# A change to a kernel

A Trainium2 kernel in raw Bass. Each change is traced through the code before it is run; then its result is given, and at the end why.

## The inputs

From the reference program:

~~~python
kernel_name = 'mk_rec_standalone_d1_rec_r8_f6aee1'
~~~

The reference program's inputs, by name, type and shape:

~~~text
r_items: int32 [1024, 50]
r_inputs: int32 [1024, 50]
r_alias_inputs: int32 [1024, 50]
L0_rec_item_features: float32 [12501, 128]
L0_rec_adj_row: int32 [150000]
L0_rec_adj_col: int32 [150000]
L0_rec_adj_val: float32 [150000]
L0_rec_emb: float32 [12501, 128]
L0_rec_w_1: float32 [256, 128]
L0_rec_w_2: float32 [128, 1]
L0_rec_glu1_w: float32 [128, 128]
L0_rec_glu1_b: float32 [128]
L0_rec_glu2_w: float32 [128, 128]
~~~

## The kernel

This version passes the check below. Parts that the changes do not touch are left out, as marked.

~~~python
from contextlib import ExitStack
import numpy as np
import concourse.bass as bass
from concourse import mybir
F32 = mybir.dt.float32
BF16 = mybir.dt.bfloat16
F16 = mybir.dt.float16
I32 = mybir.dt.int32
ALU = mybir.AluOpType
ACT = mybir.ActivationFunctionType
AX = mybir.AxisListType
P = 128
N, D = 12501, 128
E = 150000
EP = 125
EC = E // EP
R = 256
NB = -(-N // R)
NBLK = NB * R // P
FULL, LAST = N // P, N % P
BG = 7
CHUNKS = [240] * 5
assert sum(CHUNKS) == EC and NB % BG == 0
W = 4
RING = 4
PW = 4
PR = 4
AHEAD = 3
ROUND = W * RING
PTURN = PW * PR
K = len(CHUNKS)
assert all(EP * c % P for c in CHUNKS)
TG = [-(-EP * c // P) for c in CHUNKS]
CAPS = [-(-(t + NB - 1) // ROUND) * ROUND for t in TG]
CMAX, CAPMAX = max(CHUNKS), max(CAPS)
TILES = sum(CAPS)
TPAD = TILES + ROUND
TILE0 = [sum(CAPS[:k]) for k in range(K + 1)]
TG0 = [sum(TG[:k]) for k in range(K + 1)]
COL0 = [sum(CHUNKS[:k]) for k in range(K + 1)]
GR = 16
TURN = 16
MIX = 20
KEEP = 4
GROUPS = [-(-t // W) for t in TG]
SLOT0 = [sum(GROUPS[:k]) % GR for k in range(K)]
QUADS = [c // W for c in CAPS]
MID = CAPMAX // 2
LO = 11
COLBITS = 14
QT = -(-CAPMAX // P)
B, L = 1024, 50
ST = B // P
OBW = 512
OB = -(-N // OBW)
OG = 5
SG = 4
SGS = [(l, min(SG, L - l)) for l in range(0, L, SG)]
NG = len(SGS)
GL = 10
PIECES = 7
TR = NBLK // SG
RB = 7
RA = 10 * RB
W_K, EPS = 12.0, 1e-12
assert (NBLK - RA) % RB == 0
assert OB <= 2 * NG and OB == 5 * OG and NBLK % PIECES == 0 and ST % 2 == 0
def build(nc, x, out):
    ctx = ExitStack()
    with ctx:
        def sb(name, shape, dt):
            return ctx.enter_context(nc.sbuf_tensor(name, shape, dt))
        def sem(name):
            return ctx.enter_context(nc.semaphore(name))
        WORDS = 46176
        arena = sb("arena", [P, WORDS], F32)
        top = [0]
        def view(words, shape, dt, at=None, parts=P):
            start = top[0] if at is None else at
            if at is None:
                top[0] += words
            assert start + words <= WORDS, (start, words)
            v = arena[0:parts, start:start + words]
            if dt is not F32:
                v = v.bitcast(dt)
            names = " ".join("abcd"[:len(shape)])
            sizes = {"abcd"[n]: s for n, s in enumerate(shape)}
            if len(shape) > 1:
                v = v.rearrange(f"p ({names}) -> p {names}", **sizes)
            return v
        ACCW = NBLK * D
        acc = view(ACCW, [ACCW], F32)[:, 0:NBLK * D]
        low = top[0]
        rows = view(CMAX, [CMAX], I32)
        cols = view(CMAX, [CMAX], I32)
        vals = view(CMAX, [CMAX], F32)
        CPAD = CMAX + AHEAD * PW
        v1, v2, v3, tf, t0, t1, pk = (view(CPAD, [CPAD], F32 if n < 4 else I32) for n in range(7))
        lo, hi, qf = (view(CPAD // 2, [CPAD], dt) for dt in (F16, F16, BF16))
        r1 = view(CMAX, [CMAX], F32)
        binb = view(CMAX // 2, [CMAX], BF16)
        vb = view(CMAX // 2, [CMAX], BF16)
        oh = view(CMAX * NB // 2, [NB * CMAX], BF16)
        cnt_at = top[0]
        seen = view(CMAX * NB // 2, [NB * CMAX], F16, at=cnt_at)
        picked = view(BG * CMAX, [BG, CMAX], F32, at=cnt_at + CMAX * NB // 2)
        oht = view(PR * PW * CAPMAX // 2, [PR, PW, CAPMAX], BF16)
        ohq = view(PR * PW * P // 2, [PR, P, PW], BF16)
        ohi = view(PR * PW * 2 * P // 2, [PR, 2 * P, PW], F16)
        ohv = view(PR * PW * 3 * P // 2, [PR, 3 * P, PW], BF16)
        slot_f = view(CAPMAX, [CAPMAX], F32, at=cnt_at)
        slot_i = view(CAPMAX, [CAPMAX], I32, at=cnt_at + CAPMAX)
# ... lines 113 to 147 left out
        beta = view(L, [L], F32)
        assert max(top[0], layers) <= WORDS
        tiles_i = sb("tiles_i", [P, NB], I32)
        tiles_f = sb("tiles_f", [P, NB], F32)
# ... lines 152 to 169 left out
        ss, root, rsc = sb("ss", [P, 2], F32), sb("root", [P, 2], F32), sb("rsc", [P, 2], F32)
        iota_q = sb("iota_q", [P, P, PW], BF16)
        ident_b = sb("ident_b", [P, P], BF16)
        iota_t = sb("iota_t", [P, CAPMAX], BF16)
# ... lines 174 to 179 left out
        def bank(name):
            return ctx.enter_context(nc.psum_tensor(name, [P, 512], F32))
        ps_idx, ps_val = bank("ps_idx"), bank("ps_val")
        ps_rank = [bank("ps_rank0"), bank("ps_rank1")]
        ps_app = [ctx.enter_context(nc.psum_tensor(f"ps_app{n}", [P, W, R], F32)) for n in range(2)]
# ... lines 185 to 197 left out
        s_rank = sem("ranks_made")
        s_q = sem("places_onehot")
        s_pd = sem("perm_onehots")
        s_pa = sem("perm_values")
        s_pp = sem("perm_values_pool")
        s_pm = sem("perm_matmuls")
        s_pz = sem("perm_banks_done")
# ... lines 205 to 267 left out
        h1 = nc.dram_tensor("h1_rows", [NBLK * P, D], F32, kind="Internal").ap()
        comb = nc.dram_tensor("combined_rows", [NBLK * P, D], F32, kind="Internal").ap()
# ... lines 270 to 275 left out
        def wait(eng, s, value):
            if not isinstance(value, int) or value > 0:
                eng.wait_ge(s, value)
        def session_steps(eng, step):
            step(0, 0, False, None)
            step(1, 1, True, None)
            with eng.Fori(0, (ST - 2) // 2) as i:
                step(2 * i + 2, 0, True, (i, 0))
                step(2 * i + 3, 1, True, (i, 1))
            step(ST, 0, True, (ST // 2 - 1, 0))
            step(ST + 1, 1, False, (ST // 2 - 1, 1))
        def score_blocks(g):
            return range(max(0, 2 * g - 2), min(2 * g, OB))
        def score_block(c, j):
            i, par = c
            n = OB * par + j
            return n % 2, OB * i + n // 2 + 1, j * OBW, min(OBW, N - j * OBW)
        def evacuate_scores(eng, mine, c, j):
# ... lines 294 to 305 left out
            else:
                ins = eng.tensor_scalar(dst, ps_score[b][:, 0:w], scale, None, ALU.mult)
            ins.then_inc(s_scev[b], 1)
        units = [c // PW for c in CHUNKS]
        phases = QUADS + [TILES // W]
        mm_base = [sum(phases[:n]) for n in range(K + 2)]
        unit_base = [sum(units[:n]) for n in range(K + 1)]
        pass_quads = [sum((QUADS * 2)[:n]) for n in range(2 * K + 1)]
        g_before, g_free = [], []
        g_count, g_last = [0] * GR, [0] * GR
        for n in range(2 * K):
            k = n % K
            g_before.append(list(g_count))
            g_free.append([])
            for g in range(GROUPS[k]):
                s = (SLOT0[k] + g) % GR
                g_free[n].append(g_last[s])
                q = min((W * g + W - 1 + NB - 1) // W, QUADS[k] - 1) if g < GROUPS[k] - 1 else QUADS[k] - 1
                g_last[s] = pass_quads[n] + q + 1
                g_count[s] += 16 * min(W, TG[k] - W * g)
        block = ctx.enter_context(nc.Block())
        def loop(eng, count, body, start=0):
            if count > start:
                with eng.Fori(start, count) as i:
                    body(i)
        def merged(eng, k, apply_turn, perm_turn, finish, rank_first, rank_rest):
            rounds = min(TG[k] // W // TURN, CHUNKS[k + 1] // PW // MIX) if k + 1 < K else TG[k] // W // TURN
            def one(i):
                for h in range(TURN):
                    apply_turn(k, i * TURN, h)
                    if k + 1 < K:
                        for u in range(h * MIX // TURN, (h + 1) * MIX // TURN):
                            perm_turn(k + 1, i * MIX, u)
            loop(eng, rounds - 1, one)
            one(rounds - 1)
            if k + 1 < K:
                for u in range(rounds * MIX, CHUNKS[k + 1] // PW):
                    perm_turn(k + 1, 0, u)
                finish(k + 1)
            for q in range(rounds * TURN, QUADS[k]):
                if q == QUADS[k] - KEEP and k + 2 < K:
                    rank_first(k + 2)
# ... lines 348 to 351 left out
        def _(sp):
            def load_edges(k):
                c, at = CHUNKS[k], slice(COL0[k], COL0[k + 1])
                wait(sp, s_prep, k)
                for dst, src, s in ((rows, "row", s_rows), (cols, "col", s_cols), (vals, "val", s_vals)):
                    sp.dma_start(dst[0:EP, 0:c], x[src].rearrange("(p j) -> p j", p=EP)[:, at]).then_inc(s, 16)
            load_edges(0)
            for t, src in ((w1a, x["w1"][0:P, :]), (w1b, x["w1"][P:2 * P, :]), (g1, x["g1"]), (g2, x["g2"]),
# ... lines 360 to 364 left out
            def load_table(dst, src, s, k):
                v = dst.rearrange("p (b d) -> p b d", d=D)
                w = NBLK // PIECES
                for q in range(PIECES):
                    b = slice(q * w, min(q * w + w, FULL))
                    sp.wait_ge(s_mm, mm_base[k] + RING * q + 1)
                    sp.dma_start(v[:, b, :], src[b.start * P:b.stop * P, :].rearrange("(b p) d -> p b d",
                                                                                      p=P)).then_inc(s, 16)
                sp.dma_start(v[0:LAST, FULL, :], src[FULL * P:N, :]).then_inc(s, 16)
# ... lines 374 to 376 left out
                sp.dma_start(dst, x[src].rearrange("(t p) l -> p t l", p=P)).then_inc(s_ids, 16)
            sp.wait_ge(s_h1, 1)
            sp.dma_start(h1.rearrange("(b p) d -> p b d", p=P),
                         acc.rearrange("p (b d) -> p b d", d=D)).then_inc(s_h1w, 16)
            sp.wait_ge(s_h1w, 16)
            sp.wait_ge(s_total, 1)
            load_table(acc, x["feat"], s_feat, K)
            comb_v = comb.rearrange("(b p) d -> p b d", p=P)
            for q in range(PIECES):
                w = NBLK // PIECES
                sp.wait_ge(s_comb, q + 1)
                sp.dma_start(comb_v[:, q * w:q * w + w, :],
                             acc[:, q * w * D:(q + 1) * w * D].rearrange("p (b d) -> p b d", d=D)).then_inc(s_combw, 16)
            sp.sem_inc(s_free, 2)
            def store_scores(c):
                i, par = c
                for q in range(OB // OG):
                    m = OG * par + q
                    j = q * OG + OG - 1
                    n = OB * par + j
                    sp.wait_ge(s_scev[0], OB * i + n // 2 + 2)
                    sp.sem_inc(s_staged, 1)
                    sp.wait_ge(s_scev[1], OB * i + (n + 1) // 2 + 1)
                    sp.sem_inc(s_staged, 1)
                    w = min(OG * OBW, N - q * OG * OBW)
                    sp.dma_start(out[bass.ds((2 * i + par) * P, P), q * OG * OBW:q * OG * OBW + w],
                                 stage[:, m % 2, 0:w]).then_inc(s_out[m % 2], 16)
                    sp.wait_ge(s_out[m % 2], 16 * (OG * i + m // 2 + 1))
                    sp.sem_inc(s_free, 1)
            with sp.Fori(0, ST // 2) as i:
                store_scores((i, 0))
                store_scores((i, 1))
        @block.gpsimd
        def _(pool):
            kw = dict(allow_small_or_imprecise_dtypes=True)
            pool.iota(iota_q[:], [[1, P], [0, PW]], base=0, channel_multiplier=0, **kw).then_inc(s_const, 1)
            pool.iota(iota_t[:], [[1, CAPMAX]], base=-MID, channel_multiplier=0, **kw).then_inc(s_const, 1)
            pool.iota(iota_r[:], [[1, R]], base=0, channel_multiplier=0, **kw).then_inc(s_const, 1)
            pool.iota(iota_tq[:], [[P, QT]], base=0, channel_multiplier=1, **kw).then_inc(s_const, 1)
            pool.memset(ones_f[:], 1.0).then_inc(s_cz, 1)
            pool.memset(zero_b[:], 0.0).then_inc(s_cz, 1)
            pool.memset(ident[:], 0.0).then_inc(s_cz, 1)
            pool.wait_ge(s_cz, 3)
            pool.affine_select(out=ident[:], in_=ident[:], compare_op=ALU.not_equal, fill=1.0,
                               base=0, pattern=[[-1, P]], channel_multiplier=1).then_inc(s_const, 1)
            pool.affine_select(out=below[:], in_=ones_f[:], compare_op=ALU.is_ge, fill=0.0,
                               base=-1, pattern=[[1, P]], channel_multiplier=-1).then_inc(s_const, 1)
            pool.memset(tab[:], 0).then_inc(s_const, 1)
            pool.memset(tab_s[:], 0).then_inc(s_const, 1)
            for v in (colf, row_s, val_s, acc):
                pool.memset(v, 0.0).then_inc(s_clear, 1)
            def perm_turn(i, h):
                e, at = slice(0, EP), bass.ds(i * PTURN + h * PW, PW)
                pool.wait_ge(s_q, i * PR + h + 1)
                pool.tensor_tensor(ohv[e, h, 0:P, :], ohq[e, h], v1[e, at].unsqueeze(1).to_broadcast([EP, P, PW]),
                                   ALU.mult).then_inc(s_pp, 1)
            loop(pool, CHUNKS[0] // PTURN, lambda i: [perm_turn(i, h) for h in range(PR)])
            for n in range(2 * K):
                k = n % K
                table = x["emb"] if n < K else h1
                if n < K:
                    pool.wait_ge(s_idx, k + 1)
                if n == K:
                    pool.wait_ge(s_h1w, 16)
                for t in range(TG[k]):
                    g, slot = t // W, (SLOT0[k] + t // W) % GR
                    if t % W == 0:
                        wait(pool, s_mm, g_free[n][g])
                    at = (slot * W + t % W) * D
                    pool.indirect_dma_start(
                        out=gath[:, at:at + D], out_offset=None, in_=table[:, :],
                        in_offset=bass.IndirectOffsetOnAxis(ap=idx_s[:, TG0[k] + t:TG0[k] + t + 1], axis=0),
                    ).then_inc(s_g[slot], 16)
            pool.wait_ge(s_combw, 16 * PIECES)
            with pool.Fori(0, ST // 2) as i:
                for par in range(2):
                    pool.wait_ge(s_sidx, 2 * i + par + 1)
                    pool.sem_inc(s_cz, 1)
                    for l in range(L):
                        if l % GL == 0:
                            pool.wait_ge(s_used, (2 * i + par) * (L // GL) + l // GL + 1)
                            pool.sem_inc(s_cz, 1)
                        pool.indirect_dma_start(
                            out=seq[par][:, l, :], out_offset=None, in_=comb[:, :],
                            in_offset=bass.IndirectOffsetOnAxis(ap=idx50[:, par, l:l + 1], axis=0),
                        ).then_inc(s_seq[par][l // GL], 16)
        CONSTS, CLEARED, ADDED = 8, 4, 9
        @block.vector
        def _(dve):
            steps = [0]
            def link(ins):
                steps[0] = steps[0] + 1
                ins.then_inc(s_dve, 1)
                dve.wait_ge(s_dve, steps[0])
            def prep(k):
                c, at = CHUNKS[k], slice(0, CHUNKS[k])
                e = slice(0, EP)
                dve.wait_ge(s_rows, 16 * k + 16)
                link(dve.tensor_scalar(t0[e, 0:c], rows[e, at], 8, None, ALU.arith_shift_right))
                dve.tensor_copy(binb[e, 0:c], t0[e, 0:c])
                link(dve.tensor_scalar(t1[e, 0:c], rows[e, at], R - 1, None, ALU.bitwise_and))
                dve.wait_ge(s_cols, 16 * k + 16)
                link(dve.scalar_tensor_tensor(out=pk[e, 0:c], in0=t1[e, 0:c], scalar=float(1 << COLBITS),
                                              in1=cols[e, at], op0=ALU.mult, op1=ALU.add))
                link(dve.tensor_scalar(t0[e, 0:c], pk[e, 0:c], (1 << LO) - 1, None, ALU.bitwise_and))
                link(dve.tensor_scalar(t1[e, 0:c], pk[e, 0:c], LO, None, ALU.arith_shift_right))
                dve.tensor_scalar(lo[e, 0:c], t0[e, 0:c], 1.0 / 64, None, ALU.mult)
                dve.tensor_scalar(hi[e, 0:c], t1[e, 0:c], float(1 << LO) / 64, None, ALU.mult)
                dve.wait_ge(s_vals, 16 * k + 16)
                link(dve.tensor_copy(vb[e, 0:c], vals[e, at]))
                dve.tensor_copy(v1[e, 0:c], vb[e, 0:c])
                link(dve.tensor_tensor(r1[e, 0:c], vals[e, at], vb[e, 0:c], ALU.subtract))
                link(dve.tensor_copy(vb[e, 0:c], r1[e, 0:c]))
                dve.tensor_copy(v2[e, 0:c], vb[e, 0:c])
                link(dve.tensor_tensor(v3[e, 0:c], r1[e, 0:c], vb[e, 0:c], ALU.subtract))
                dve.sem_inc(s_prep, 1)
            def rank_first(k):
                c, e = CHUNKS[k], slice(0, EP)
                oh2, seen2 = (v[e, 0:NB * c].rearrange("p (b c) -> p b c", c=c) for v in (oh, seen))
                prep(k)
                for b in range(NB):
                    ins = dve.tensor_scalar(oh2[:, b, :], binb[e, 0:c], iota_r[e, b:b + 1], None, ALU.is_equal)
                ins.then_inc(s_oh, 1)
                dve.wait_ge(s_oh, k + 1)
                link(dve.tensor_tensor_scan(seen[e, 0:NB * c], ones_f[e, 0:1].to_broadcast([EP, NB * c]),
                                            oh[e, 0:NB * c], 0.0, ALU.mult, ALU.add))
                link(dve.tensor_copy(upto[e, :].unsqueeze(2), seen2[:, :, c - 1:c]))
                dve.tensor_copy(hist[e, 0:1], upto[e, 0:1])
                link(dve.tensor_tensor(hist[e, 1:NB], upto[e, 1:NB], upto[e, 0:NB - 1], ALU.subtract))
                dve.sem_inc(s_hist, 1)
                link(dve.tensor_tensor(upto[e, :], hist[e, :], upto[e, :], ALU.subtract))
                for g in range(NB // BG):
                    at = slice(g * BG * c, (g + 1) * BG * c)
                    dve.tensor_tensor(seen[e, at], seen[e, at], oh[e, at], ALU.mult).then_inc(s_pick, 1)
                dve.wait_ge(s_cum, k + 1)
                link(dve.tensor_copy(tiles_f[:], ps_rank[1][:, 0:NB]))
                link(dve.tensor_tensor_scan(tiles_inc[:], ones_f[:, 0:NB], tiles_f[:], 0.0, ALU.mult, ALU.add))
                link(dve.scalar_tensor_tensor(out=base[:], in0=tiles_inc[:], scalar=-1.0, in1=tiles_f[:],
                                              op0=ALU.add, op1=ALU.subtract))
                link(dve.tensor_tensor(base[e, :], base[e, :], ps_rank[1][e, NB:2 * NB], ALU.add))
                link(dve.tensor_tensor(base[e, :], base[e, :], upto[e, :], ALU.add))
                dve.sem_inc(s_base, 1)
                link(dve.tensor_copy(tiles_i[:], tiles_inc[:]))
                link(dve.tensor_scalar(tiles_i[:], tiles_i[:], 7, None, ALU.arith_shift_right))
                link(dve.scalar_tensor_tensor(out=tiles_inc[:], in0=tiles_i[:], scalar=1.0, in1=iota_r[:, 0:NB],
                                              op0=ALU.add, op1=ALU.add))
                link(dve.tensor_tensor(past[:], iota_tq[:].unsqueeze(2).to_broadcast([P, QT, NB - 1]),
                                       tiles_inc[:, 0:NB - 1].unsqueeze(1).to_broadcast([P, QT, NB - 1]),
                                       ALU.is_ge))
                link(dve.tensor_reduce(bin_of[:], past[:], AX.X, ALU.add))
                dve.tensor_scalar(bin_at[:], bin_of[:], float(R), None, ALU.mult).then_inc(s_binof, 1)
                link(dve.scalar_tensor_tensor(out=tile_of[:], in0=iota_tq[:], scalar=float(-MID), in1=bin_of[:],
                                              op0=ALU.add, op1=ALU.subtract))
                for q in range(QT):
                    link(dve.tensor_scalar(sel[:, q, 0:TG[k]], iota_t[:, 0:TG[k]], tile_of[:, q:q + 1], None,
                                           ALU.is_equal))
            def rank_rest(k):
                c, e = CHUNKS[k], slice(0, EP)
                dve.wait_ge(s_row1, k + 1)
                to = slice(TILE0[k], TILE0[k + 1])
                link(dve.tensor_copy(tab[0:1, to], ps_rank[1][0:1, 0:CAPS[k]]))
                link(dve.scalar_tensor_tensor(out=slot_f[0:1, 0:CAPS[k]], in0=ps_rank[1][0:1, 0:CAPS[k]],
                                              scalar=-1.0 / R, in1=iota_t[0:1, 0:CAPS[k]], op0=ALU.mult, op1=ALU.add))
                link(dve.tensor_scalar(slot_i[0:1, 0:CAPS[k]], slot_f[0:1, 0:CAPS[k]], float(TG[k] - 1 - MID),
                                       float(MID + W * SLOT0[k]), ALU.min, ALU.add))
                link(dve.tensor_scalar(slot_i[0:1, 0:CAPS[k]], slot_i[0:1, 0:CAPS[k]], GR * W - 1, None,
                                       ALU.bitwise_and))
                dve.tensor_scalar(tab_s[0:1, to], slot_i[0:1, 0:CAPS[k]], float(D), None, ALU.mult).then_inc(s_slot, 1)
                dve.wait_ge(s_rank, k + 1)
                link(dve.tensor_copy(pk[e, 0:c], ps_rank[0][e, 0:c]))
                link(dve.tensor_scalar(t0[e, 0:c], pk[e, 0:c], 7, None, ALU.arith_shift_right))
                link(dve.tensor_scalar(t1[e, 0:c], pk[e, 0:c], P - 1, None, ALU.bitwise_and))
                dve.scalar_tensor_tensor(out=tf[e, 0:c], in0=t0[e, 0:c], scalar=float(-MID), in1=binb[e, 0:c],
                                         op0=ALU.add, op1=ALU.add)
                link(dve.tensor_copy(qf[e, 0:c], t1[e, 0:c]))
            def make_unit(at0, n, k, made):
                e, cap, at = slice(0, EP), CAPS[k], bass.ds(at0, PW)
                def each(v):
                    return v[e, at].unsqueeze(1).to_broadcast([EP, P, PW])
                dve.tensor_tensor(ohq[e, n], iota_q[e], each(qf), ALU.is_equal).then_inc(s_q, 1)
                for u in range(PW):
                    dve.tensor_scalar(oht[e, n, u, 0:cap], iota_t[e, 0:cap], tf[e, bass.ds(at0 + u, 1)], None,
                                      ALU.is_equal)
                dve.wait_ge(s_q, made)
                dve.tensor_tensor(ohi[e, n, 0:P, :], ohq[e, n], each(lo), ALU.mult)
                dve.tensor_tensor(ohi[e, n, P:2 * P, :], ohq[e, n], each(hi), ALU.mult).then_inc(s_pd, 1)
            def start_perm(k):
                for n in range(AHEAD):
                    make_unit(n * PW, n, k, unit_base[k] + n + 1)
            def perm_turn(k, first, u):
                if isinstance(first, int) and first + u + AHEAD >= units[k]:
                    return
                dve.wait_ge(s_pm, unit_base[k] + first + u + 1)
                make_unit(first * PW + (u + AHEAD) * PW, (u + AHEAD) % PR, k,
                          unit_base[k] + AHEAD + first + u + 1)
            def evacuate(k):
                cap, at = CAPS[k], slice(TILE0[k], TILE0[k + 1])
                dve.wait_ge(s_pz, k + 1)
                dve.wait_ge(s_pd, unit_base[k + 1])
                word = arena[:, word_at:word_at + cap].bitcast(I32)
                part = arena[:, part_at:part_at + cap].bitcast(I32)
                link(dve.tensor_scalar(word, ps_idx[:, 0:cap], 64.0, None, ALU.mult))
                link(dve.tensor_scalar(part, word, (1 << COLBITS) - 1, None, ALU.bitwise_and))
                dve.tensor_copy(colf[:, 0:cap], part).then_inc(s_colf, 1)
                link(dve.tensor_scalar(word, word, COLBITS, None, ALU.arith_shift_right))
                link(dve.tensor_copy(row_s[:, at], word))
                link(dve.tensor_copy(val_s[:, at], ps_val[:, 0:cap]))
                dve.sem_inc(s_ev, 1)
                dve.wait_ge(s_ct, k + 1)
                dve.tensor_copy(colt, ps_rank[1][:, 0:QT * P]).then_inc(s_ctc, 1)
                dve.wait_ge(s_dense, k + 1)
                dve.tensor_copy(idx_s[:, TG0[k]:TG0[k + 1]], ps_rank[0][:, 0:TG[k]]).then_inc(s_idx, 1)
            def make_hot(t, n, u):
                at = bass.ds(t, 1)
                return dve.tensor_scalar(hot[:, n, u, :], iota_r[:], row_s[:, at], val_s[:, at],
                                         ALU.is_equal, ALU.mult)
            bins = [[dve.alloc_register(f"bin_{h}_{u}") for u in range(2 * W)] for h in range(2)]
            def load_bins(t, pair):
                dve.load(bins[pair % 2], tab[0:1, bass.ds(t, 2 * W)])
            def start_apply(k):
                first = TILE0[k] if k < K else 0
                load_bins(first, 0)
                wait(dve, s_hot, mm_base[k])
                for n in range(2):
                    for u in range(W):
                        ins = make_hot(first + n * W + u, n, u)
                    ins.then_inc(s_hot, 1)
            def apply_turn(k, i, h):
                n = h % 2
                t = i * W + ((TILE0[k] if k < K else 0) + h * W)
                done = mm_base[k] * W + ADDED
                offs = [dve.snap(r, min_val=0, max_val=(NB - 1) * R)
                        for r in bins[h // 2 % 2][n * W:n * W + W]]
                ahead = not (isinstance(i, int) and i + h + 2 >= phases[k])
                dve.wait_ge(s_mm, mm_base[k] + i + h + 1)
                for u in range(W):
                    part = target(k)[:, bass.ds(offs[u], R)]
                    dve.wait_ge(s_acc, done + i * W + h * W + u)
                    ins = dve.tensor_tensor(part, part, ps_app[n][:, u, :], ALU.add)
                    ins.then_inc(s_acc, 1)
                    if n and u == 1 and ahead:
                        load_bins(t + W, h // 2 + 1)
                    if ahead:
# ... lines 620 to 622 left out
            def target(k):
                return acc if k < K else total
# ... lines 625 to 629 left out
            start_perm(0)
            loop(dve, CHUNKS[0] // PTURN - 1, lambda i: [perm_turn(0, i * PR, h) for h in range(PR)])
            for u in range(units[0] - PR, units[0]):
                perm_turn(0, 0, u)
            dve.wait_ge(s_clear, CLEARED)
# ... lines 635 to 650 left out
            link(dve.tensor_copy(items_f, items_i))
            link(dve.tensor_scalar(wrap, items_f, 0.0, float(N), ALU.is_lt, ALU.mult))
            link(dve.tensor_tensor(items_f, items_f, wrap, ALU.add))
            link(dve.tensor_scalar(items_f, items_f, 0.0, float(N - 1), ALU.max, ALU.min))
# ... lines 655 to 662 left out
            def select(i):
                dve.wait_ge(s_sel, ST * i + 1)
                for t in range(ST):
                    dve.scalar_tensor_tensor(out=scrap[:, t, :], in0=iota_r[:, 0:L], scalar=alias_f[:, t, bass.ds(i, 1)],
                                             in1=items_f[:, t, :], op0=ALU.is_equal, op1=ALU.mult,
                                             accum_out=idx_f[:, t, bass.ds(i, 1)]).then_inc(s_sel, 1)
            loop(dve, L, lambda i: [select(i), [apply_turn(K, i * RING, h) for h in range(RING)]])
# ... lines 670 to 678 left out
            for q in range(PIECES):
                at = slice(q * w, q * w + w)
                dve.scalar_tensor_tensor(out=acc[:, at], in0=total[:, at], scalar=1.0 / 3, in1=acc[:, at],
                                         op0=ALU.mult, op1=ALU.add).then_inc(s_comb, 1)
            def fill_session(t, par):
                dve.tensor_copy(idx50[:, par, :], idx_f[:, t, :] if isinstance(t, int) else
                                idx_f[:, bass.ds(t, 1), :].rearrange("p a l -> p (a l)")).then_inc(s_sidx, 1)
# ... lines 686 to 688 left out
            def squares(i):
                dve.wait_ge(s_rss[1], RB * i + RB)
                for u in range(RB):
                    b = bass.ds(i * RB + (RA + u), 1)
                    row = total3[:, b, :].rearrange("p a d -> p (a d)")
                    dve.scalar_tensor_tensor(out=square[:, 1, u, :], in0=row, scalar=1.0, in1=row, op0=ALU.mult,
                                             op1=ALU.mult, accum_out=row_ss[:, b]).then_inc(s_rss[1], 1)
            loop(dve, (NBLK - RA) // RB, squares)
            dve.wait_ge(s_combw, 16 * PIECES)
            fill_session(1, 1)
            dve.sem_inc(s_used, 2 * (L // GL))
            dve.wait_ge(s_rroot, 1)
            link(dve.tensor_scalar(row_n[:], row_n[:], 1.0 / 3, EPS, ALU.mult, ALU.max))
            link(dve.reciprocal(row_n[:], row_n[:]))
            link(dve.tensor_scalar(row_n[:], row_n[:], 1.0 / 3, None, ALU.mult))
            def scale_rows(first, count, n, r):
                wait(dve, s_turned, r - 1)
                dve.tensor_tensor(turn_in[:, n, 0:count, :], total3[:, bass.ds(first, count), :],
                                  row_n[:, bass.ds(first, count)].unsqueeze(2).to_broadcast([P, count, D]),
                                  ALU.mult).then_inc(s_scaled, 1)
            scale_rows(0, SG, 0, 0)
            scale_rows(SG, SG, 1, 1)
            def scale_two(i):
                for n in range(2):
                    scale_rows(i * 2 * SG + n * SG, SG, n, 2 * i + n)
            loop(dve, TR // 2, scale_two, 1)
            scale_rows(TR * SG, NBLK - TR * SG, 0, TR)
            def add_places(sums, rows, weights, g, s, before, read, reads):
# ... lines 717 to 721 left out
                for u in range(wl):
                    if g == 0:
                        ins = dve.tensor_scalar(sums[:, u, :], rows[:, u, :], weights(u), None, ALU.mult)
                    else:
                        ins = dve.scalar_tensor_tensor(out=sums[:, u, :], in0=rows[:, l0 + u, :],
                                                       scalar=weights(l0 + u), in1=sums[:, u, :],
                                                       op0=ALU.mult, op1=ALU.add)
                ins.then_inc(s, 1)
            def join(sums, s, before):
                dve.wait_ge(s, before + NG)
                h = SG // 2
                dve.tensor_tensor(sums[:, 0:h, :], sums[:, 0:h, :], sums[:, h:SG, :], ALU.add).then_inc(s_join, 1)
            def step(t, par, gated, c):
                first = not (isinstance(t, int) and t >= ST)
                def gather_side(g):
                    dve.wait_ge(s_tr, t * NG + g + 1)
                    add_places(hs, seq[par], lambda l: mask[:, bass.ds(t, 1), l], g, s_hsl, t * NG,
                               s_hsn, t)
                def gate_side(g):
                    l0, wl = SGS[g]
                    dve.wait_ge(s_bt, (t - 1) * NG + g + 1)
                    at = slice(l0, l0 + wl)
                    dve.tensor_tensor(beta[:, at], ps_beta[g % 2][:, at],
                                      mask[:, bass.ds(t - 1, 1), at].rearrange("p a l -> p (a l)"),
                                      ALU.mult).then_inc(s_beta, 1)
                    dve.wait_ge(s_beta, (t - 1) * NG + g + 1)
                    add_places(sess, seq[1 - par], lambda l: beta[:, l:l + 1], g, s_sel_l, (t - 1) * NG,
# ... lines 749 to 753 left out
                def gate_input(g):
                    l0, wl = SGS[g]
                    if g == 0:
                        dve.wait_ge(s_hwc, t)
                    dve.wait_ge(s_z, (t - 1) * NG + g + 1)
                    wait(dve, s_bt, (t - 1) * NG + g - 1)
                    dve.tensor_tensor(gate[:, ((1 - par) * NG + g) % 2, 0:wl * P].rearrange("p (l s) -> p l s", s=P),
                                      ps_hid[0][:, 0:wl * P].rearrange("p (l s) -> p l s", s=P),
                                      hs_w.unsqueeze(1).to_broadcast([P, wl, P]), ALU.add).then_inc(s_zin, 1)
                for g in range(NG):
                    if gated and g:
# ... lines 765 to 777 left out
                if first:
# ... lines 779 to 782 left out
                    wait(dve, s_ht, t)
                    dve.tensor_scalar(hs_n, hs[:, 0, :], cinv[:, bass.ds(t, 1)], None, ALU.mult).then_inc(s_hsn, 1)
                if gated:
                    gate_side(NG - 2)
# ... lines 787 to 791 left out
                    dve.wait_ge(s_sess, t)
                    dve.scalar_tensor_tensor(out=sess_sq, in0=sess_n, scalar=1.0, in1=sess_n, op0=ALU.mult,
                                             op1=ALU.mult, accum_out=ss[:, 1 - par:2 - par]).then_inc(s_ss, 1)
                if first and not (isinstance(t, int) and t + 2 > ST):
                    fill_session(t + 2, par)
                if gated:
# ... lines 798 to 801 left out
                    dve.reciprocal(r, r).then_inc(s_rsteps, 1)
                    dve.wait_ge(s_rsteps, 2 * t)
                    dve.tensor_scalar(r, r, W_K, None, ALU.mult).then_inc(s_rsc, 1)
            dve.sem_inc(s_scev[0], 1)
            session_steps(dve, step)
        @block.tensor
        def _(pe):
            pe.wait_ge(s_const, CONSTS)
            pe.sem_inc(s_pm, PR - AHEAD)
            pe.sem_inc(s_pickf, BG)
            pe.wait_ge(s_w, 16 * 7)
            pe.transpose(ps_app[0][:, 0, 0:P], g1[:], ident[:])
            pe.transpose(ps_app[0][:, 0, P:2 * P], g2[:], ident[:])
            pe.transpose(ps_app[0][:, 1, 0:L], pos[:], ident[0:L, 0:L]).then_inc(s_wt, 1)
            pe.wait_ge(s_wtc, 3)
            pe.matmul(ps_app[0][:, 1, L:2 * L], w1a[:], pos_t[:], start=True, stop=True).then_inc(s_wt, 1)
            pe.wait_ge(s_wtc, 4)
            def rank_first(k):
                c, e = CHUNKS[k], slice(0, EP)
                seen2 = seen[e, 0:NB * c].rearrange("p (b c) -> p b c", c=c)
                pe.wait_ge(s_hist, k + 1)
                pe.matmul(ps_rank[1][:, 0:NB], ones_f[e, :], hist[e, :], start=True, stop=True)
                pe.matmul(ps_rank[1][:, NB:2 * NB], below[e, :], hist[e, :], start=True,
                          stop=True).then_inc(s_cum, 1)
                dst = ps_rank[0][e, 0:c]
                pe.matmul(dst, zero_b[:, e], iota_t[:, 0:c], start=True, stop=False, skip_group_check=True)
                for b in range(NB):
                    if b % BG == 0:
                        pe.wait_ge(s_pick, k * (NB // BG) + b // BG + 1)
                    pe.matmul(dst, ident_b[e, e], seen2[:, b, :], start=False, stop=False, skip_group_check=True)
                pe.wait_ge(s_binof, k + 1)
                for q in range(-(-CAPS[k] // P)):
                    w = min(P, CAPS[k] - q * P)
                    ins = pe.matmul(ps_rank[1][0:1, q * P:q * P + w], bin_at[:, q:q + 1], ident[:, 0:w],
                                    start=True, stop=True)
                ins.then_inc(s_row1, 1)
            def rank_rest(k):
                c, e = CHUNKS[k], slice(0, EP)
                dst = ps_rank[0][e, 0:c]
                def add_bases(i):
                    for u in range(BG):
                        pe.wait_ge(s_based, k * NB + i * BG + u + 1)
                        pe.matmul(dst, ident[e, e], picked[e, u, 0:c], start=False, stop=False,
                                  skip_group_check=True).then_inc(s_pickf, 1)
                loop(pe, NB // BG, add_bases)
                pe.matmul(dst, zero_b[:, e], iota_t[:, 0:c], start=False, stop=True,
                          skip_group_check=True).then_inc(s_rank, 1)
            def open_banks(k):
                if k:
                    pe.wait_ge(s_ev, k)
                for b in (ps_idx, ps_val):
                    pe.matmul(b[:, 0:CAPS[k]], zero_b[:, :], iota_t[:, 0:CAPS[k]], start=True, stop=False,
                              skip_group_check=True)
            def perm_turn(k, i, h):
                n, cap = h % PR, CAPS[k]
                pe.wait_ge(s_pd, unit_base[k] + i + h + 1)
                pe.wait_ge(s_pa, unit_base[k] + i + h + 1)
                if k == 0:
                    pe.wait_ge(s_pp, i + h + 1)
                for u in range(PW):
                    o = oht[0:EP, n, u, 0:cap]
                    for m in range(2):
                        pe.matmul(ps_idx[:, 0:cap], ohi[0:EP, n, m * P:m * P + P, u], o,
                                  start=False, stop=False, skip_group_check=True)
                    for m in range(3):
                        ins = pe.matmul(ps_val[:, 0:cap], ohv[0:EP, n, m * P:m * P + P, u], o,
                                        start=False, stop=False, skip_group_check=True)
                ins.then_inc(s_pm, 1)
            def close_banks(k):
                for b in (ps_idx, ps_val):
                    ins = pe.matmul(b[:, 0:CAPS[k]], zero_b[:, :], iota_t[:, 0:CAPS[k]], start=False, stop=True,
                                    skip_group_check=True)
                ins.then_inc(s_pz, 1)
                pe.wait_ge(s_colf, k + 1)
                for q in range(QT):
                    ins = pe.transpose(ps_rank[1][:, q * P:q * P + P], colf[:, q * P:q * P + P], ident[:])
                ins.then_inc(s_ct, 1)
                pe.wait_ge(s_ctc, k + 1)
                for q in range(QT):
                    ins = pe.matmul(ps_rank[0][:, 0:TG[k]], colt[:, q * P:q * P + P], sel[:, q, 0:TG[k]],
                                    start=q == 0, stop=q == QT - 1)
                ins.then_inc(s_dense, 1)
            slots = [[pe.alloc_register(f"slot_{h}_{u}") for u in range(W)] for h in range(2)]
            def apply_quad(n, i, h):
                k, b = n % K, h % 2
                ph = min(n, K)
                at = pass_quads[n] - mm_base[ph]
                pe.load(slots[b], tab_s[0:1, bass.ds(i * W + (TILE0[k] + h * W), W)])
                offs = [pe.snap(r, min_val=0, max_val=(GR * W - 1) * D) for r in slots[b]]
                pe.wait_ge(s_hot, mm_base[ph] + at + i + h + 1)
                if h < GROUPS[k]:
                    slot = (SLOT0[k] + h) % GR
                    got = 16 * sum(min(W, TG[k] - W * g) for g in range(h % GR, h + 1, GR))
                    pe.wait_ge(s_g[slot], g_before[n][slot] + got + i * (W * 16 // TURN))
                pe.wait_ge(s_acc, ADDED + (mm_base[ph] + at + i + h - 1) * W)
                for u in range(W):
                    for r in range(R // P):
                        ins = pe.matmul(ps_app[b][:, u, r * P:r * P + P], hot[:, b, u, r * P:r * P + P],
                                        gath[:, bass.ds(offs[u], D)], start=True, stop=True)
                ins.then_inc(s_mm, 1)
            rank_first(0)
            rank_rest(0)
            open_banks(0)
            loop(pe, CHUNKS[0] // PTURN, lambda i: [perm_turn(0, i * PR, h) for h in range(PR)])
            close_banks(0)
            rank_first(1)
            rank_rest(1)
            for k in range(K):
                if k + 1 < K:
                    open_banks(k + 1)
                pe.wait_ge(s_slot, k + 1)
                merged(pe, k, apply_quad, perm_turn, close_banks, rank_first, rank_rest)
            for k in range(K):
                rounds = TG[k] // W // TURN
                loop(pe, rounds, lambda i: [apply_quad(K + k, i * TURN, h) for h in range(TURN)])
                for q in range(rounds * TURN, QUADS[k]):
                    apply_quad(K + k, 0, q)
            def turn_rows(count, n, r):
                pe.wait_ge(s_scaled, r + 1)
                wait(pe, s_norm, r - 1)
                for b in range(count):
                    ins = pe.transpose(ps_turn[n][:, b * P:b * P + P], turn_in[:, n, b, :], ident[:])
                ins.then_inc(s_turned, 1)
# ... lines 925 to 929 left out
            def scores(c, j):
                i, par = c
                b, n, at, w = score_block(c, j)
                if j == 0:
                    pe.wait_ge(s_sstc, 2 * i + par + 1)
                pe.wait_ge(s_scev[b], n)
                pe.matmul(ps_score[b][:, 0:w], sess_t[:, par, :], total[:, at:at + w],
                          start=True, stop=True).then_inc(s_sc[b], 1)
# ... lines 938 to 940 left out
                def turn(g):
                    l0, wl = SGS[g]
                    n = (par * NG + g) % 2
                    wait(pe, s_seqt, t * NG + g - 1)
                    for l in range(l0, l0 + wl):
                        if l % GL == 0:
                            pe.wait_ge(s_seq[par][l // GL], (half + 1) * (16 * GL))
                        ins = pe.transpose(ps_turn[n][:, (l - l0) * P:(l - l0 + 1) * P], seq[par][:, l, :], ident[:])
                    ins.then_inc(s_tr, 1)
                def hidden(g):
                    l0, wl = SGS[g]
                    pe.wait_ge(s_seqt, t * NG + g + 1)
                    wait(pe, s_tanh, t * NG + g)
                    pe.matmul(ps_hid[1][:, 0:wl * P], w1b[:], seq_t[:, (par * NG + g) % 2, 0:wl * P],
                              start=True, stop=True).then_inc(s_m1, 1)
                def gate_input(g):
                    l0, wl = SGS[g]
                    pe.wait_ge(s_tanh, (t - 1) * NG + g + 1)
                    wait(pe, s_zin, (t - 1) * NG + g)
                    pe.matmul(ps_hid[0][:, 0:wl * P], g1_t[:], nh[:, l0 * P:(l0 + wl) * P], start=True,
                              stop=True).then_inc(s_z, 1)
                def weigh(g):
                    l0, wl = SGS[g]
                    pe.wait_ge(s_gate, (t - 1) * NG + g + 1)
                    if g >= 2:
                        pe.wait_ge(s_beta, (t - 1) * NG + g - 1)
                    n = ((1 - par) * NG + g) % 2
                    for l in range(l0, l0 + wl):
                        ins = pe.matmul(ps_beta[g % 2][:, l:l + 1], gate[:, n, (l - l0) * P:(l - l0 + 1) * P], w2[:],
                                        start=True, stop=True)
                    ins.then_inc(s_bt, 1)
# ... lines 972 to 1001 left out
        def _(act):
            def rank(k):
                c, e = CHUNKS[k], slice(0, EP)
                oh2 = oh[e, 0:NB * c].rearrange("p (b c) -> p b c", c=c)
                act.wait_ge(s_base, k + 1)
                def pick_bases(i):
                    for u in range(BG):
                        act.wait_ge(s_pickf, k * NB + i * BG + u + 1)
                        b = bass.ds(i * BG + u, 1)
                        act.activation(picked[e, u, 0:c], oh2[:, b, :].rearrange("p a c -> p (a c)"), ACT.Copy,
                                       scale=base[e, b]).then_inc(s_based, 1)
                loop(act, NB // BG, pick_bases)
            def perm_turn(k, i, h):
                n, e = h, slice(0, EP)
                act.wait_ge(s_q, unit_base[k] + i * PR + h + 1)
                for u in range(PW):
                    at = bass.ds(i * PTURN + h * PW + u, 1)
                    for m, v in enumerate((v1, v2, v3)):
                        if k == 0 and m == 0:
                            continue
                        ins = act.activation(ohv[e, n, m * P:m * P + P, u], ohq[e, n, :, u], ACT.Copy,
                                             scale=v[e, at])
                ins.then_inc(s_pa, 1)
# ... lines 1025 to 1030 left out
            for k in range(K):
                rank(k)
                loop(act, CHUNKS[k] // PTURN, lambda i: [perm_turn(k, i, h) for h in range(PR)])
            act.wait_ge(s_l2, 1)
            total3 = total.rearrange("p (b d) -> p b d", d=D)
            act.sem_inc(s_rss[0], RB)
            def squares(i):
                act.wait_ge(s_rss[0], RB * i + RB)
                for u in range(RB):
                    b = bass.ds(i * RB + u, 1)
                    act.activation(square[:, 0, u, :], total3[:, b, :].rearrange("p a d -> p (a d)"), ACT.Square,
                                   accum_out=row_ss[:, b]).then_inc(s_rss[0], 1)
# ... lines 1043 to 1046 left out
            def place(first, count, n, r):
                act.wait_ge(s_turned, r + 1)
                act.activation(total[:, bass.ds(first * P, count * P)], ps_turn[n][:, 0:count * P],
                               ACT.Copy).then_inc(s_norm, 1)
# ... lines 1051 to 1054 left out
                def hidden(g):
                    l0, wl = SGS[g]
                    act.wait_ge(s_m1, t * NG + g + 1)
                    for l in range(l0, l0 + wl):
                        ins = act.activation(nh[:, l * P:l * P + P], ps_hid[1][:, (l - l0) * P:(l - l0 + 1) * P],
                                             ACT.Tanh, bias=pos_w[:, L - 1 - l:L - l])
                    ins.then_inc(s_tanh, 1)
                def copy(g):
                    l0, wl = SGS[g]
                    n = (par * NG + g) % 2
                    act.wait_ge(s_tr, t * NG + g + 1)
                    wait(act, s_m1, t * NG + g - 1)
                    act.activation(seq_t[:, n, 0:wl * P], ps_turn[n][:, 0:wl * P], ACT.Copy).then_inc(s_seqt, 1)
                def gates(g):
                    l0, wl = SGS[g]
                    act.wait_ge(s_zin, (t - 1) * NG + g + 1)
                    z = gate[:, ((1 - par) * NG + g) % 2, 0:wl * P]
                    act.activation(z, z, ACT.Sigmoid, bias=gb[:]).then_inc(s_gate, 1)
# ... lines 1073 to 1102 left out
_INS = {"items": "r_items", "inputs": "r_inputs", "alias": "r_alias_inputs", "feat": "L0_rec_item_features",
        "row": "L0_rec_adj_row", "col": "L0_rec_adj_col", "val": "L0_rec_adj_val", "emb": "L0_rec_emb",
        "w1": "L0_rec_w_1", "w2": "L0_rec_w_2", "g1": "L0_rec_glu1_w", "gb": "L0_rec_glu1_b", "g2": "L0_rec_glu2_w"}
def kernel(**inputs):
# ... lines 1107 to 1110 left out
    for name, full in _INS.items():
        a = np.ascontiguousarray(inputs[full])
        arrays[f"in_{name}"] = a
        x[name] = nc.dram_tensor(f"in_{name}", a.shape, mybir.dt.from_np(a.dtype), kind="ExternalInput").ap()
    out = nc.dram_tensor("scores", (B, N), F32, kind="ExternalOutput").ap()
# ... lines 1116 to 1119 left out
~~~

## The check

Each version is built for the chip and then run in the instruction-level simulator with its race detector on. The run must end, and the outputs must be finite and agree with the reference within bounds. A version can fail by a data race, a semaphore race, a deadlock, NaN or inf, wrong values, a read of memory that it has not written, or a refusal by the build. The simulator fills memory that was never written with NaN and refuses most reads of bytes that still belong to an earlier tile.

## Change 1, to the kernel above

~~~diff
--- before.py
+++ after.py
@@ -41,8 +41,10 @@
 GR = 16
 TURN = 16
 MIX = 20
+LAG = 1
 KEEP = 4
 GROUPS = [-(-t // W) for t in TG]
+assert all((c // PW - 1) * TURN // MIX + LAG < g for c, g in zip(CHUNKS[1:], GROUPS))
 SLOT0 = [sum(GROUPS[:k]) % GR for k in range(K)]
 QUADS = [c // W for c in CAPS]
 MID = CAPMAX // 2
@@ -431,6 +433,11 @@
                 pool.tensor_tensor(ohv[e, h, 0:P, :], ohq[e, h], v1[e, at].unsqueeze(1).to_broadcast([EP, P, PW]),
                                    ALU.mult).then_inc(s_pp, 1)
             loop(pool, CHUNKS[0] // PTURN, lambda i: [perm_turn(i, h) for h in range(PR)])
+            def upper(k, u):
+                e, at = slice(0, EP), slice(u * PW, u * PW + PW)
+                pool.wait_ge(s_q, unit_base[k] + u + 1)
+                pool.tensor_tensor(ohi[e, u % PR, P:2 * P, :], ohq[e, u % PR],
+                                   hi[e, at].unsqueeze(1).to_broadcast([EP, P, PW]), ALU.mult).then_inc(s_pp, 1)
             for n in range(2 * K):
                 k = n % K
                 table = x["emb"] if n < K else h1
@@ -441,6 +448,10 @@
                 for t in range(TG[k]):
                     g, slot = t // W, (SLOT0[k] + t // W) % GR
                     if t % W == 0:
+                        if n < K - 1:
+                            for u in range(units[k + 1]):
+                                if u * TURN // MIX + LAG == g:
+                                    upper(k + 1, u)
                         wait(pool, s_mm, g_free[n][g])
                     at = (slot * W + t % W) * D
                     pool.indirect_dma_start(
@@ -558,8 +569,10 @@
                     dve.tensor_scalar(oht[e, n, u, 0:cap], iota_t[e, 0:cap], tf[e, bass.ds(at0 + u, 1)], None,
                                       ALU.is_equal)
                 dve.wait_ge(s_q, made)
-                dve.tensor_tensor(ohi[e, n, 0:P, :], ohq[e, n], each(lo), ALU.mult)
-                dve.tensor_tensor(ohi[e, n, P:2 * P, :], ohq[e, n], each(hi), ALU.mult).then_inc(s_pd, 1)
+                ins = dve.tensor_tensor(ohi[e, n, 0:P, :], ohq[e, n], each(lo), ALU.mult)
+                if k == 0:
+                    ins = dve.tensor_tensor(ohi[e, n, P:2 * P, :], ohq[e, n], each(hi), ALU.mult)
+                ins.then_inc(s_pd, 1)
             def start_perm(k):
                 for n in range(AHEAD):
                     make_unit(n * PW, n, k, unit_base[k] + n + 1)
@@ -856,8 +869,7 @@
                 n, cap = h % PR, CAPS[k]
                 pe.wait_ge(s_pd, unit_base[k] + i + h + 1)
                 pe.wait_ge(s_pa, unit_base[k] + i + h + 1)
-                if k == 0:
-                    pe.wait_ge(s_pp, i + h + 1)
+                pe.wait_ge(s_pp, unit_base[k] + i + h + 1)
                 for u in range(PW):
                     o = oht[0:EP, n, u, 0:cap]
                     for m in range(2):
~~~

### Trace

1. Hunks, in order.
 - Constants: adds `LAG = 1` and an assert over `CHUNKS[1:]` and `GROUPS`.
 - Pool: adds `upper(k, u)`. It waits on `s_q`, reads `ohq[e, u % PR]` and `hi`, writes `ohi[e, u % PR, P:2 * P, :]` and increments `s_pp`.
 - Pool gather loop: for `n < K - 1`, at the head of each group, it runs those `upper(k + 1, u)` with `u * TURN // MIX + LAG == g`.
 - DVE `make_unit`: the upper half of `ohi` is written only for `k == 0`. `s_pd` is attached to whichever write is last.
 - PE `perm_turn`: the `s_pp` wait now applies to every chunk, at `unit_base[k] + i + h + 1`.

2. Constants. `CHUNKS` is five of 240 and `units` is 60 each, so `unit_base` is 0, 60, 120, 180, 240, 300. `TG` = ceil(30000/128) = 235 and `GROUPS` = 59. `NB` = 49, so `CAPS` = 288 (283 rounded up to 16) and `QUADS` = 72. The assert gives 59*16//20 + 1 = 48 < 59, which holds. The names it uses are all defined above it.

3. Does every unit get exactly one `upper`? u=0 and u=1 give g=1, u=2 gives g=2, u=30 gives g=25, u=59 gives g=48. Each u maps to one g in 1..48, all below 59, and the order in u is kept. Passes n=0..3 serve chunks 1..4. Chunk 0's pool `perm_turn` gives 60 increments of `s_pp`, and each later chunk gives 60 more. Unit u of chunk k is therefore increment `unit_base[k] + u + 1`, exactly PE's new wait. For k=0 the base is 0, so that wait is unchanged. Only Pool increments `s_pp`.

4. Operand legality. All three operands are in SBUF, which GpSimd may access. Inputs are BF16 `ohq` and F16 `hi`, output F16, the same dtypes the removed DVE instruction used. GpSimd already runs a mixed-dtype multiply with the same broadcast shape for `ohv`. The largest `hi` is 2047*32 = 65504, an F16 value, multiplied by 0 or 1, so no rounding enters. `at` ends at 240, inside `CPAD`.

5. Is `hi` written before Pool reads it? `prep` writes `hi[e, 0:c]` with no link of its own, but later linked DVE instructions follow it, and the Trainium skill's VectorE and PSUM pages describe that queue as strict FIFO. `ohq` is written by the instruction carrying `.then_inc(s_q, 1)`, and Pool waits for `unit_base[k] + u + 1`. ACT takes `v1` and `ohq` through the same semaphore. Pool's input is covered.

6. Can Pool overwrite `ohi` upper while PE still reads it? For slot reuse, DVE turn p waits `s_pm >= unit_base + p + 1`. PE pre-increments `s_pm` by `PR - AHEAD` = 1, so unit p-1 has finished its matmuls. DVE then makes unit p+3, in slot (p+3)%4 = (p-1)%4. Pool's write comes after that unit's `s_q`. Example u=7: p=4, PE unit 3 done, slot 3. The chain is PE, `s_pm`, DVE, `s_q`, Pool, which is closed.

7. Can DVE overwrite `ohq` while Pool reads it? DVE rewrites the slot of unit u only after PE finishes unit u, and PE's unit u waits for `s_pp` at u. So Pool's read is done. This needs the new unconditional PE wait, which is present.

8. Chunk boundary. Units 0..2 of chunk k+1 come from `start_perm`, which has no `s_pm` wait. The call sites after chunk 0 are left out. `evacuate(k)` waits `s_pz >= k + 1`, which PE raises after all of that chunk's matmuls, and each waited for `s_pp`. DVE already needs that order for its own `oht` and `ohq` slots. Chunk 0's DVE writes of upper are ordered before Pool's chunk 1 writes by the same chain.

9. Aliasing. `seen` and `picked` start at `cnt_at` and span 5880 + 1680 = 7560 words. `oht` takes 0..2304, `ohq` to 3328, `ohi` to 5376, so `ohi` lies under `seen`. Before: PE's last reads for the ranking end before `s_rank`, which DVE waits for in `rank_rest(k)` before `qf` exists, and `s_q` follows. After: `merged` calls `finish(k + 1)` before `rank_first(k + 2)`, so `s_pz` orders Pool's writes ahead of the new `seen`. It also orders Pool's reads of `hi` ahead of the next `prep`.

10. Does removing the second DVE multiply weaken `s_pd`? `ins` is now the lower-half write, the last instruction of the unit, behind the `oht` writes. PE gets the lower half by `s_pd`, the upper by `s_pp` and the values by `s_pa`. All halves have a wait.

11. Is there a cycle, since Pool now holds gathers behind DVE units? At group g, the largest unit is ceil(1.25g)-1. For g=16 that is u=19, made by DVE turn p=16, which sits after `apply_turn` at h=13 (13*20//16 = 16). That needs `s_mm` for quad 13, hence gather group 13, already issued. It also needs PE unit 15, which is in PE's turn 12 (range 15..16) and whose `upper` is at group 13. Groups 14 and 15 are not needed, so no cycle here.

12. First trip: g=1 needs u=0 and 1, both from `start_perm`, which does not depend on groups past 0. Group 2 needs u=2, also from `start_perm`. Group 3 needs u=3, DVE turn 0, after quad 0. Last trip: g=48 needs u=59, DVE turn 56, in h=45 overall (45*20//16 = 56), so quad 45 and groups up to 45. Lead is always at least two groups.

13. The reverse direction: PE's unit u waits for Pool to reach group 0.8u+1, with the gathers of earlier groups issued. `g_free` for group g >= 16 asks for the quad of group g-16, (4(g-16)+51)//4 = g-4, to be done. u=59 sits in PE turn 47 after quad 47; Pool before group 48's gathers has passed group 47, which needed quad 43. For u=0 in turn 0, group 0 of the pass was gated by `s_idx >= k + 1`, which `evacuate(k)` raises before that pass's turns, and, after the first pass, by the previous pass's quad 55, long done.

14. Between passes, Pool stops at group 1 until `start_perm(k + 1)`. The previous pass's tail quads 48..71 use its own gathers, all issued before Pool enters the new pass, so that tail, `rank_first` and `rank_rest` can proceed. For n = 4 and above no `upper` is queued and PE asks for none beyond 300.

15. Remaining: the DVE/GpSimd shared port is an exclusive lock by the Trainium skill's SBUF page, which costs time rather than order. No SBUF space is added.

16. Weighing: no printed line leaves an access unordered. The riskiest new access is Pool's write of `ohi[e, u % PR, P:2 * P, :]`; it is closed by `s_pm` before `s_q` on one side and PE's `pool`-fed `s_pp` wait on the other. The chief remaining doubt is the unprinted placement of `start_perm`. The forecast is a pass.

Verdict before the run: it passes the check (chance of passing: 88 in 100).

### Result

The version passed the check.

## Why change 1 passed

A near version deadlocked:

~~~text
DeadlockException: Deadlock detected!
simulate(): machine quiescent with 40 timeline(s) still parked — deadlock:
  core 0 I-11353: parked on SemWait { wait: SyncWait { sync_type: semaphore, id: 147, ant_name: Some("tile_products"), wait_mode: sem_ge_reg, wait_value: None, wait_reg: Some("DVE_tmp_11349") }, receive_overhead_ns: 11 }
  core 0 I-34507: parked on SemWait { wait: SyncWait { sync_type: semaphore, id: 119, ant_name: Some("perm_values_pool"), wait_mode: sem_ge_reg, wait_value: None, wait_reg: Some("PE_tmp_34502") }, receive_overhead_ns: 29 }
~~~

From that version to this one:

~~~diff
--- before.py
+++ after.py
@@ -42,5 +42,5 @@
 TURN = 16
 MIX = 20
-LAG = 6
+LAG = 1
 KEEP = 4
 GROUPS = [-(-t // W) for t in TG]
~~~

The easiest break is a cycle between Pool's queue and PE's. Since PE now waits on `s_pp` for every chunk, Pool's `upper` for unit u must not sit behind a gather group that needs a quad PE runs only after unit u. Pool runs groups in order behind `wait(pool, s_mm, g_free[n][g])`. Within a pass, group g >= 16 needs quad g-4. PE reaches unit u after quad h, with h at least floor(0.8u).

`LAG = 1` puts `upper` at group floor(0.8u)+1, behind groups up to floor(0.8u), whose latest need is quad floor(0.8u)-4.

With `LAG = 6`, unit 14 sits at group 17, behind group 16's gathers. They need quad 12 finished. PE meets unit 14 at h = 11, with quads 0 to 11 done, and waits on `s_pp` before quad 12. The cycle closes.

The message shows this: a wait with a PE register on `perm_values_pool`, which is `s_pp`, and a DVE wait on `tile_products`, likely `s_mm` (its declaration is left out). Pool's own wait is not printed, so the exact unit is the code's count. The new assert passes for both (48 and 53 are below 59). The rule comes from the code; the message confirms a deadlock.

The trace in hindsight. The forecast was right. Step 13 decided it: group g needs quad g-4, while unit 59 follows quad 47 and only quad 43 was needed. Steps 11 and 12 close the other direction.

Step 4 is false in "The largest `hi` is 2047*32 = 65504": with column at most 12500 the top is 2046*32 = 65472, and 2047 is only the 11-bit ceiling. Step 5 is false in "VectorE and PSUM pages describe that queue as strict FIFO": the PSUM and TensorE pages do, and the VectorE page does not; it warns that a same-engine read-after-write needs a semaphore.

Steps 8 and 14 rested on the left-out placement of `start_perm`. The pass settles that doubt, and the other ordering doubts, for the simulator; on a chip, not run.

To carry over. When work that another engine waits for is inserted into an in-order queue of slot-recycling gathers, compute for each item the latest slot release that precedes it in the queue, and compare it with the last step the waiting engine has finished when it parks.
